# Attention B output projection deferred by one more batch: `project` split into four pieces, `normal` and `expand` made separate steps, schedule and epilogue reworked

A Trainium2 kernel in raw Bass, reviewed for correctness before it was run.

## The reference

~~~python
import numpy as np
import jax
import jax.numpy as jnp
def _softmax(x, axis=-1):
    return jax.nn.softmax(x, axis=axis)
def _gelu(x):
    return jax.nn.gelu(x, approximate=True)
def _silu(x):
    return jax.nn.silu(x)
def _sigmoid(x):
    return jax.nn.sigmoid(x)
def _layernorm(x, axis=-1, eps=1e-05):
    m = jnp.mean(x, axis=axis, keepdims=True)
    v = jnp.var(x, axis=axis, keepdims=True)
    return (x - m) / jnp.sqrt(v + eps)
def _scatter_add(tgt, idx, src, axis=0):
    return tgt.at[idx].add(src)
def _segment_sum(src, seg, n):
    return jax.ops.segment_sum(src, seg, n)
kernel_name = 'mk_hybrid_d1_jaxref_r8_58bbe9'
def setup_inputs(seed: int=0):
    np.random.seed(seed)
    _w = jnp.asarray
    def _L0_attn_a_setup():
        import jax, jax.numpy as jnp
        import numpy as np
        D_MODEL = 128
        N_HEADS = 16
        D_HEAD = 64
        BATCH = 4
        SEQ = 256
        NEG = -1000000000.0
        key = jax.random.key(seed)
        k1, k2, k3, k4, k5 = jax.random.split(key, 5)
        x = jax.random.normal(k1, (BATCH, SEQ, D_MODEL), dtype=jnp.float32)
        std = 0.02
        wq = jax.random.normal(k2, (N_HEADS, D_HEAD, D_MODEL), dtype=jnp.float32) * std
        wk = jax.random.normal(k3, (N_HEADS, D_HEAD, D_MODEL), dtype=jnp.float32) * std
        wv = jax.random.normal(k4, (N_HEADS, D_HEAD, D_MODEL), dtype=jnp.float32) * std
        wo = jax.random.normal(k5, (D_MODEL, N_HEADS * D_HEAD), dtype=jnp.float32) * std
        return {'x': x, 'wq': wq, 'wk': wk, 'wv': wv, 'wo': wo}
    _L0_attn_a_in = _L0_attn_a_setup()
    def _L0_attn_b_setup():
        import jax, jax.numpy as jnp
        import numpy as np
        N_HEADS = 16
        key = jax.random.key(seed)
        k_x, k_q, k_k, k_v, k_o = jax.random.split(key, 5)
        N, S, D = (8, 512, 128)
        scale = 0.02
        return {'x': jax.random.normal(k_x, (N, S, D), dtype=jnp.float32), 'Wq': jax.random.normal(k_q, (D, D), dtype=jnp.float32) * scale, 'Wk': jax.random.normal(k_k, (D, D), dtype=jnp.float32) * scale, 'Wv': jax.random.normal(k_v, (D, D), dtype=jnp.float32) * scale, 'Wo': jax.random.normal(k_o, (D, D), dtype=jnp.float32) * scale, 'bo': jnp.zeros((D,), dtype=jnp.float32)}
    _L0_attn_b_in = _L0_attn_b_setup()
    def _L0_ffn_setup():
        import jax, jax.numpy as jnp
        import numpy as np
        B, T, D = (8, 512, 128)
        NUM_SLOTS = 64
        TOP_K = 8
        DQ = D // 4
        DH = D // 2
        def _forward(x, slot_init, w1, b1, w2, b2, tau, Wih, Whh, bih, bhh, wq, bq, wk, bk, wv, bv, ln_g, ln_b, wvp, bvp, wo, bo):
            Bx, Tx, Dx = x.shape
            S = jnp.broadcast_to(slot_init[None], (Bx, NUM_SLOTS, Dx)).astype(x.dtype)
            slot_mean = jnp.broadcast_to(S.mean(axis=1, keepdims=True), (Bx, Tx, Dx))
            ctx = jnp.concatenate([x, slot_mean], axis=-1)
            h = jax.nn.gelu(ctx @ w1 + b1, approximate=False)
            route_logits = (h @ w2 + b2) / (jnp.abs(tau) + 0.1)
            topk_vals, topk_idx = jax.lax.top_k(route_logits, TOP_K)
            topk_w = jax.nn.softmax(topk_vals, axis=-1)
            alpha = (jax.nn.one_hot(topk_idx, NUM_SLOTS, dtype=x.dtype) * topk_w[..., None]).sum(axis=-2)
            slot_input = jnp.einsum('bts,btd->bsd', alpha, x)
            denom = alpha.sum(axis=1) + 1e-08
            si = slot_input / denom[..., None]
            gi = si @ Wih.T + bih
            gh = S @ Whh.T + bhh
            i_r, i_z, i_n = jnp.split(gi, 3, axis=-1)
            h_r, h_z, h_n = jnp.split(gh, 3, axis=-1)
            r = jax.nn.sigmoid(i_r + h_r)
            z = jax.nn.sigmoid(i_z + h_z)
            n = jnp.tanh(i_n + r * h_n)
            S_new = (1.0 - z) * n + z * S
            q = S_new @ wq + bq
            k = S_new @ wk + bk
            v = S_new @ wv + bv
            scale = DQ ** (-0.5)
            attn = jax.nn.softmax(jnp.einsum('bsq,btq->bst', q, k) * scale, axis=-1)
            S_comm = jnp.einsum('bst,btd->bsd', attn, v)
            y = S_new + S_comm
            mu = y.mean(axis=-1, keepdims=True)
            var = y.var(axis=-1, keepdims=True)
            y = (y - mu) * jax.lax.rsqrt(var + 1e-05) * ln_g + ln_b
            slot_values = y @ wvp + bvp
            out = jnp.einsum('bts,bsd->btd', alpha, slot_values)
            return out @ wo + bo
        key = jax.random.key(seed)
        ks = jax.random.split(key, 24)
        n = lambda k, shp, s=0.02: jax.random.normal(k, shp, dtype=jnp.float32) * s
        return {'x': jax.random.normal(ks[0], (B, T, D), dtype=jnp.float32), 'slot_init': n(ks[1], (NUM_SLOTS, D)), 'w1': n(ks[2], (2 * D, DH)), 'b1': jnp.zeros((DH,)), 'w2': n(ks[3], (DH, NUM_SLOTS)), 'b2': jnp.zeros((NUM_SLOTS,)), 'tau': jnp.ones((1,)), 'Wih': n(ks[4], (3 * D, D)), 'Whh': n(ks[5], (3 * D, D)), 'bih': jnp.zeros((3 * D,)), 'bhh': jnp.zeros((3 * D,)), 'wq': n(ks[6], (D, DQ)), 'bq': jnp.zeros((DQ,)), 'wk': n(ks[7], (D, DQ)), 'bk': jnp.zeros((DQ,)), 'wv': n(ks[8], (D, D)), 'bv': jnp.zeros((D,)), 'ln_g': jnp.ones((D,)), 'ln_b': jnp.zeros((D,)), 'wvp': n(ks[9], (D, D)), 'bvp': jnp.zeros((D,)), 'wo': n(ks[10], (D, D)), 'bo': jnp.zeros((D,))}
    _L0_ffn_in = _L0_ffn_setup()
    _d = {'L0_attn_a_x': _L0_attn_a_in['x'], 'L0_attn_a_wq': _L0_attn_a_in['wq'], 'L0_attn_a_wk': _L0_attn_a_in['wk'], 'L0_attn_a_wv': _L0_attn_a_in['wv'], 'L0_attn_a_wo': _L0_attn_a_in['wo'], 'L0_attn_b_Wq': _L0_attn_b_in['Wq'], 'L0_attn_b_Wk': _L0_attn_b_in['Wk'], 'L0_attn_b_Wv': _L0_attn_b_in['Wv'], 'L0_attn_b_Wo': _L0_attn_b_in['Wo'], 'L0_attn_b_bo': _L0_attn_b_in['bo'], 'L0_ffn_slot_init': _L0_ffn_in['slot_init'], 'L0_ffn_w1': _L0_ffn_in['w1'], 'L0_ffn_b1': _L0_ffn_in['b1'], 'L0_ffn_w2': _L0_ffn_in['w2'], 'L0_ffn_b2': _L0_ffn_in['b2'], 'L0_ffn_tau': _L0_ffn_in['tau'], 'L0_ffn_Wih': _L0_ffn_in['Wih'], 'L0_ffn_Whh': _L0_ffn_in['Whh'], 'L0_ffn_bih': _L0_ffn_in['bih'], 'L0_ffn_bhh': _L0_ffn_in['bhh'], 'L0_ffn_wq': _L0_ffn_in['wq'], 'L0_ffn_bq': _L0_ffn_in['bq'], 'L0_ffn_wk': _L0_ffn_in['wk'], 'L0_ffn_bk': _L0_ffn_in['bk'], 'L0_ffn_wv': _L0_ffn_in['wv'], 'L0_ffn_bv': _L0_ffn_in['bv'], 'L0_ffn_ln_g': _L0_ffn_in['ln_g'], 'L0_ffn_ln_b': _L0_ffn_in['ln_b'], 'L0_ffn_wvp': _L0_ffn_in['wvp'], 'L0_ffn_bvp': _L0_ffn_in['bvp'], 'L0_ffn_wo': _L0_ffn_in['wo'], 'L0_ffn_bo': _L0_ffn_in['bo']}
    _x0 = _d['L0_attn_a_x']
    _d['L0_attn_a_x'] = jax.random.normal(jax.random.fold_in(jax.random.key(seed), 1), (16, 256, 128), dtype=_x0.dtype)
    del _x0
    return _d
def reference(L0_attn_a_x, L0_attn_a_wq, L0_attn_a_wk, L0_attn_a_wv, L0_attn_a_wo, L0_attn_b_Wq, L0_attn_b_Wk, L0_attn_b_Wv, L0_attn_b_Wo, L0_attn_b_bo, L0_ffn_slot_init, L0_ffn_w1, L0_ffn_b1, L0_ffn_w2, L0_ffn_b2, L0_ffn_tau, L0_ffn_Wih, L0_ffn_Whh, L0_ffn_bih, L0_ffn_bhh, L0_ffn_wq, L0_ffn_bq, L0_ffn_wk, L0_ffn_bk, L0_ffn_wv, L0_ffn_bv, L0_ffn_ln_g, L0_ffn_ln_b, L0_ffn_wvp, L0_ffn_bvp, L0_ffn_wo, L0_ffn_bo):
    def _L0_attn_a_ref(x, wq, wk, wv, wo):
        import jax, jax.numpy as jnp
        import numpy as np
        D_MODEL = 128
        N_HEADS = 16
        D_HEAD = 64
        BATCH = 4
        SEQ = 256
        NEG = -1000000000.0
        b, s, _ = x.shape
        scale = jnp.sqrt(jnp.asarray(D_HEAD, x.dtype))
        q = jnp.einsum('bsd,hed->bhse', x, wq)
        k = jnp.einsum('bsd,hed->bhse', x, wk)
        v = jnp.einsum('bsd,hed->bhse', x, wv)
        scores = jnp.einsum('bhse,bhte->bhst', q, k) / scale
        causal_mask = jnp.triu(jnp.ones((s, s), dtype=bool), k=1)
        scores = jnp.where(causal_mask, jnp.asarray(NEG, scores.dtype), scores)
        weights = jax.nn.softmax(scores, axis=-1)
        heads = jnp.einsum('bhst,bhte->bhse', weights, v)
        concat = heads.transpose(0, 2, 1, 3).reshape(b, s, N_HEADS * D_HEAD)
        return concat @ wo.T
    def _L0_attn_b_ref(x, Wq, Wk, Wv, Wo, bo):
        import jax, jax.numpy as jnp
        import numpy as np
        N_HEADS = 16
        N, S, D = x.shape
        H = N_HEADS
        hd = D // H
        q = (x @ Wq.T).reshape(N, S, H, hd).transpose(0, 2, 1, 3)
        k = (x @ Wk.T).reshape(N, S, H, hd).transpose(0, 2, 1, 3)
        v = (x @ Wv.T).reshape(N, S, H, hd).transpose(0, 2, 1, 3)
        att = jnp.einsum('nqhd,nkhd->nhqk', q, k)
        att = jax.nn.softmax(att / jnp.sqrt(jnp.asarray(hd, x.dtype)), axis=3)
        out = jnp.einsum('nhqk,nkhd->nqhd', att, v).reshape(N, S, D)
        return out @ Wo.T + bo
    def _L0_ffn_ref(x, slot_init, w1, b1, w2, b2, tau, Wih, Whh, bih, bhh, wq, bq, wk, bk, wv, bv, ln_g, ln_b, wvp, bvp, wo, bo):
        import jax, jax.numpy as jnp
        import numpy as np
        B, T, D = (8, 512, 128)
        NUM_SLOTS = 64
        TOP_K = 8
        DQ = D // 4
        DH = D // 2
        def _forward(x, slot_init, w1, b1, w2, b2, tau, Wih, Whh, bih, bhh, wq, bq, wk, bk, wv, bv, ln_g, ln_b, wvp, bvp, wo, bo):
            Bx, Tx, Dx = x.shape
            S = jnp.broadcast_to(slot_init[None], (Bx, NUM_SLOTS, Dx)).astype(x.dtype)
            slot_mean = jnp.broadcast_to(S.mean(axis=1, keepdims=True), (Bx, Tx, Dx))
            ctx = jnp.concatenate([x, slot_mean], axis=-1)
            h = jax.nn.gelu(ctx @ w1 + b1, approximate=False)
            route_logits = (h @ w2 + b2) / (jnp.abs(tau) + 0.1)
            topk_vals, topk_idx = jax.lax.top_k(route_logits, TOP_K)
            topk_w = jax.nn.softmax(topk_vals, axis=-1)
            alpha = (jax.nn.one_hot(topk_idx, NUM_SLOTS, dtype=x.dtype) * topk_w[..., None]).sum(axis=-2)
            slot_input = jnp.einsum('bts,btd->bsd', alpha, x)
            denom = alpha.sum(axis=1) + 1e-08
            si = slot_input / denom[..., None]
            gi = si @ Wih.T + bih
            gh = S @ Whh.T + bhh
            i_r, i_z, i_n = jnp.split(gi, 3, axis=-1)
            h_r, h_z, h_n = jnp.split(gh, 3, axis=-1)
            r = jax.nn.sigmoid(i_r + h_r)
            z = jax.nn.sigmoid(i_z + h_z)
            n = jnp.tanh(i_n + r * h_n)
            S_new = (1.0 - z) * n + z * S
            q = S_new @ wq + bq
            k = S_new @ wk + bk
            v = S_new @ wv + bv
            scale = DQ ** (-0.5)
            attn = jax.nn.softmax(jnp.einsum('bsq,btq->bst', q, k) * scale, axis=-1)
            S_comm = jnp.einsum('bst,btd->bsd', attn, v)
            y = S_new + S_comm
            mu = y.mean(axis=-1, keepdims=True)
            var = y.var(axis=-1, keepdims=True)
            y = (y - mu) * jax.lax.rsqrt(var + 1e-05) * ln_g + ln_b
            slot_values = y @ wvp + bvp
            out = jnp.einsum('bts,bsd->btd', alpha, slot_values)
            return out @ wo + bo
        return _forward(x, slot_init, w1, b1, w2, b2, tau, Wih, Whh, bih, bhh, wq, bq, wk, bk, wv, bv, ln_g, ln_b, wvp, bvp, wo, bo)
    x = L0_attn_a_x
    x = x + _L0_attn_a_ref(_layernorm(x, axis=-1), L0_attn_a_wq, L0_attn_a_wk, L0_attn_a_wv, L0_attn_a_wo)
    x = x + _L0_ffn_ref(_layernorm(x, axis=-1), L0_ffn_slot_init, L0_ffn_w1, L0_ffn_b1, L0_ffn_w2, L0_ffn_b2, L0_ffn_tau, L0_ffn_Wih, L0_ffn_Whh, L0_ffn_bih, L0_ffn_bhh, L0_ffn_wq, L0_ffn_bq, L0_ffn_wk, L0_ffn_bk, L0_ffn_wv, L0_ffn_bv, L0_ffn_ln_g, L0_ffn_ln_b, L0_ffn_wvp, L0_ffn_bvp, L0_ffn_wo, L0_ffn_bo)
    x = x + _L0_attn_b_ref(_layernorm(x, axis=-1), L0_attn_b_Wq, L0_attn_b_Wk, L0_attn_b_Wv, L0_attn_b_Wo, L0_attn_b_bo)
    x = x + _L0_ffn_ref(_layernorm(x, axis=-1), L0_ffn_slot_init, L0_ffn_w1, L0_ffn_b1, L0_ffn_w2, L0_ffn_b2, L0_ffn_tau, L0_ffn_Wih, L0_ffn_Whh, L0_ffn_bih, L0_ffn_bhh, L0_ffn_wq, L0_ffn_bq, L0_ffn_wk, L0_ffn_bk, L0_ffn_wv, L0_ffn_bv, L0_ffn_ln_g, L0_ffn_ln_b, L0_ffn_wvp, L0_ffn_bvp, L0_ffn_wo, L0_ffn_bo)
    return x
_drawn_inputs = setup_inputs
def setup_inputs(seed=0):
    import zlib
    import numpy as np
    out = dict(_drawn_inputs(seed))
    spreads = {'L0_attn_b_bo': (0.0, 0.1),
     'L0_ffn_b1': (0.0, 0.8),
     'L0_ffn_b2': (0.0, 0.8),
     'L0_ffn_bih': (0.0, 0.1),
     'L0_ffn_bhh': (0.0, 0.354),
     'L0_ffn_bq': (0.0, 2.0),
     'L0_ffn_bk': (0.0, 2.0),
     'L0_ffn_bv': (0.0, 0.1),
     'L0_ffn_ln_g': (1.0, 0.6),
     'L0_ffn_ln_b': (0.0, 0.8),
     'L0_ffn_bvp': (0.0, 0.1),
     'L0_ffn_bo': (0.0, 0.1)}
    factors = {'L0_attn_a_wq': 8.0,
     'L0_attn_a_wk': 8.0,
     'L0_attn_b_Wq': 8.0,
     'L0_attn_b_Wk': 8.0,
     'L0_attn_b_Wv': 4.706,
     'L0_attn_b_Wo': 4.579,
     'L0_ffn_slot_init': 8.0,
     'L0_ffn_w1': 8.0,
     'L0_ffn_w2': 8.0,
     'L0_ffn_Wih': 5.427,
     'L0_ffn_Whh': 8.0,
     'L0_ffn_wq': 64.0,
     'L0_ffn_wk': 34.231,
     'L0_ffn_wv': 5.589}
    for name, (base, spread) in spreads.items():
        noise = np.random.default_rng([zlib.crc32(name.encode()), seed]).standard_normal(out[name].shape)
        drawn = base * np.exp(spread * noise) if base else spread * noise
        out[name] = jnp.asarray(drawn.astype(out[name].dtype))
    for name, factor in factors.items():
        out[name] = (out[name] * factor).astype(out[name].dtype)
    return out
~~~

## The kernel before

This version passed the check below.

Parts that the change does not touch are left out, as marked.

~~~python
import concourse.bass as bass
from concourse import mybir
from contextlib import ExitStack
import numpy as np
F32 = mybir.dt.float32
F16 = mybir.dt.float16
BF16 = mybir.dt.bfloat16
ACT = mybir.ActivationFunctionType
ALU = mybir.AluOpType
X_AXIS = mybir.AxisListType.X
NB, SEQ, D = 16, 256, 128
NT = NB * SEQ // 128
QT = SEQ // 128
H = 16
EA = 64
EB = D // H
GA = H // 4
NS, TOPK, DQ, DH = 64, 8, D // 4, D // 2
EPS = 1e-5
V_UP = 32.0
CHUNKS = 2
CB = NB // CHUNKS
CT = CB * QT
PAIRS = CB // 2
MASKED = -1e30
TAKEN = -3e38
W = EA + 1
ROLLS = H // 2
HV = 10
TB = 8
class Chain:
# ... lines 32 to 37 left out
    def enter(self, trip, per):
        self.looped, self.before, self.per = trip * per, self.count, per
    def leave(self, trips):
        assert self.count - self.before == self.per, (self.count - self.before, self.per)
        self.looped, self.count = 0, self.before + trips * self.per
def a_steps(first=False, last=False):
    steps = []
    for g in range(GA):
        prepare = not (last and g == GA - 1)
        def put(cond, *new):
            steps.extend((kind, g, n) for kind, n in new if cond)
        put(True, ("exps", 0))
        put(prepare, ("qk", 0))
        put(True, ("exps", 1))
        put(prepare, ("qk", 1))
        put(True, ("exps", 2))
        put(g == 1 and not first, ("project", 0))
        put(prepare, ("max", 0), ("v", 0), ("max", 1))
        put(True, ("pv", 0))
        put(prepare, ("max", 2))
        put(True, ("pv", 1))
        put(not (first and g == 0), ("turn", 0))
        put(g == 1 and not last, ("norm", 0))
        put(g == 2 and not last, ("apply", 0), ("xt", 0))
        put(prepare, ("maxrow", 0))
        put(True, ("normal", 0))
    return steps
def b_steps(par, first=False, ahead=True, ahead2=True):
    one, two = ahead, ahead2
    steps = []
    def put(cond, *names):
        if cond:
            steps.extend((n[0], par, n[1]) if isinstance(n, tuple) else (n, par, 0) for n in names)
    put(True, "soft")
    put(one, "v", ("roll", 0), ("roll", 1))
    put(not first, ("gather", 1))
    put(one, ("roll", 2))
    put(not first, "expand")
    put(True, "sumexp")
    put(one, ("roll", 3))
    put(True, ("weigh", 0), ("weigh", 1))
    put(one, ("roll", 4), ("dots", 0))
    put(not first, "project")
    put(one, ("roll", 5))
    put(two, "norm")
    put(True, ("weigh", 2))
    put(one, ("roll", 6), ("flip", 0))
    put(two, "apply", "xt")
    put(not first, "add")
    put(one, ("roll", 7))
    put(two, "qk")
    put(one, ("dots", 1))
    put(True, ("gather", 0))
    put(one, ("flip", 1))
    return steps
A_PROLOGUE = [("norm", 3, 0), ("apply", 3, 0), ("xt", 3, 0), ("qk", 3, 0), ("qk", 3, 1), ("v", 3, 0),
              ("max", 3, 0), ("max", 3, 1), ("max", 3, 2), ("maxrow", 3, 0)]
A_EPILOGUE = [("turn", 0, 0), ("project", 0, 0)]
B_PROLOGUE = [("norm", 0, 0), ("apply", 0, 0), ("xt", 0, 0), ("qk", 0, 0), ("v", 1, 0)]
for m in range(ROLLS):
    B_PROLOGUE += [("roll", 1, m)] + ([("dots", 1, m // 4)] if m % 4 == 3 else [])
B_PROLOGUE += [("flip", 1, 0), ("flip", 1, 1), ("norm", 1, 0), ("apply", 1, 0), ("xt", 1, 0), ("qk", 1, 0)]
B_EPILOGUE = [("gather", 0, 1), ("expand", 0, 0), ("project", 0, 0), ("add", 0, 0)]
R_STEPS = ("qk", "v", "turn", "project", "xt", "maxrow")
def fills_of(steps):
    return [s for s in steps if s[0] in R_STEPS]
A_PLAN = [(A_PROLOGUE, -1, None), (a_steps(first=True), 0, None), (a_steps(), 1, NB - 2),
          (a_steps(last=True), NB - 1, None), (A_EPILOGUE, NB, None)]
B_PLAN = [(B_PROLOGUE, -1, None), (b_steps(0, first=True) + b_steps(1), 0, None),
          (b_steps(0) + b_steps(1), 1, NB // 2 - 2),
          (b_steps(0, ahead2=False) + b_steps(1, ahead=False, ahead2=False), NB // 2 - 1, None),
          (B_EPILOGUE, NB // 2, None)]
class Fill:
    def __init__(self, number, looped, former):
        self.bank, self.count, self.former = number % 2, number + 1 + looped, former
def run_plan(eng, plan, do, chain=None, per=0):
    number, history = 0, []
    for steps, index, trips in plan:
        mine = fills_of(steps)
        if trips:
            assert len(mine) % 2 == 0 and [f[0] for f in history[-2:]] == mine[-2:]
            with eng.Fori(0, trips) as i:
                if chain:
                    chain.enter(i, per)
                past, k = [(f, index - 1 + i) for f in mine[-2:]], 0
                for step in steps:
                    fill = None
                    if step[0] in R_STEPS:
                        fill = Fill(number + k, i * len(mine), past[-2])
                        past.append((step, index + i))
                        k += 1
                    do(step, index + i, fill)
            if chain:
                chain.leave(trips)
            history += [(f, index + trips - 1) for f in mine]
            number += trips * len(mine)
        else:
            for step in steps:
                fill = None
                if step[0] in R_STEPS:
                    fill = Fill(number, 0, history[-2] if len(history) >= 2 else None)
                    history.append((step, index))
                    number += 1
                do(step, index, fill)
WEIGHTS = ["ident", "identb", "mask_q", "mask_k", "onehot", "roll", "heads", "rowmask",
           "a_wqk", "a_wv", "a_wo", "b_wqkv", "b_wo", "b_bo", "slot", "slot_t", "w1a", "w1b", "b1", "w2b", "tau",
           "wih_t", "whh_t", "bih", "bhh", "wq", "bq", "wk", "bk", "wv", "bv", "ln_g", "ln_b", "wvp", "wvp_t",
           "bvp", "wo", "bo"]
def build(nc, x_in, w_in, out):
    ctx = ExitStack()
    with ctx:
        def sb(name, shape, dt=F32, stage=ctx):
            return stage.enter_context(nc.sbuf_tensor(name, shape, dt))
        def sem(name):
            return ctx.enter_context(nc.semaphore(name))
        w = {n: sb("w_" + n, list(w_in[n].shape), w_in[n].dtype) for n in WEIGHTS}
        ident, identb = w["ident"], w["identb"]
        ones = sb("ones", [128, 128])
        a_wqk_h, a_wqk_l = sb("a_wqk_h", [128, 8, 2, 128], F16), sb("a_wqk_l", [128, 8, 2, 128], F16)
        a_wv_h, a_wv_l = sb("a_wv_h", [128, H * EA], F16), sb("a_wv_l", [128, H * EA], F16)
# ... lines 158 to 165 left out
        X = sb("X", [128, NT, D])
# ... lines 167 to 203 left out
        b_st = sb("b_st", [128, 2, 2 * SEQ])
        b_v = sb("b_v", [128, 2, QT, 2 * H, EB])
        b_e = sb("b_e", [128, 2, QT, H, H])
        b_m, b_rs = sb("b_m", [128, QT, H]), sb("b_rs", [128, 2, QT, H])
        b_w8 = sb("b_w8", [128, QT, H, EB, H])
        b_s = sb("b_s", [128, 2, QT, H * EB])
        b_o = sb("b_o", [128, QT, H, EB])
        b_ox = sb("b_ox", [128, QT, EB, H, TB])
        PS = [ctx.enter_context(nc.psum_tensor(f"PS{i}", [128, 512], F32)) for i in range(8)]
        R, T, M, O = PS[0:2], PS[2:4], PS[4:6], PS[6:8]
# ... lines 214 to 218 left out
        def mm3(pe, dst, ah, al, bh, bl, start, stop):
            pe.matmul(dst, ah, bh, start=start, stop=False, skip_group_check=True)
            pe.matmul(dst, ah, bl, start=False, stop=False, skip_group_check=True)
            return pe.matmul(dst, al, bh, start=False, stop=stop, skip_group_check=True)
        def wait(eng, semaphore, value):
            if not (isinstance(value, int) and value <= 0):
                eng.wait_ge(semaphore, value)
        def norm_stats(dve, link, X, tile, n):
            for t in range(n):
                ins = dve.bn_stats(stats[:, t, :], X[:, bass.ds(tile + t, 1), :].rearrange("p a d -> p (a d)"))
            link(ins)
            dve.memset(gate[:, :], 0.0)
            for t in range(n):
                ins = dve.bn_aggr(mv[:, t, :], stats[:, t, :])
            return ins
        def norm_rstd(pool, link, n):
            link(pool.tensor_tensor(veps[:, 0:n], mv[:, 0:n, 1], eps[:, 0:n], ALU.add))
            return pool.tensor_tensor(rstd[:, 0:n], veps[:, 0:n], minus_half[:, 0:n], ALU.pow)
        def norm_apply(dve, X, tile, n, dst):
            for t in range(n):
                ins = dve.tensor_scalar(dst[:, t, 0:D], X[:, bass.ds(tile + t, 1), :].rearrange("p a d -> p (a d)"),
                                        mv[:, t, 0:1], rstd[:, t:t + 1], ALU.subtract, ALU.mult)
            return ins
        a_filled = sem("a_filled")
        a_stats, a_rstd, a_normed = sem("a_stats"), sem("a_rstd"), sem("a_normed")
# ... lines 244 to 248 left out
        def a_read(step, b):
            kind, g, j = step
            u = GA * b + g
            return {"qk": (a_lo, 2 * (u + 1) + j + 1), "v": (a_values, u + 2), "maxrow": (a_maxrow, u + 2),
                    "turn": (a_turned, u), "project": (a_added, b), "xt": (a_xl, b + 2)}[kind]
        def bank3(g, j):
            return (3 * g + j) % 2
        a_even = sem("a_even")
        def evens(u, exps):
            return 2 * u + exps + 1
        def a_tensor(pe):
            def do(step, b, fill):
# ... lines 261 to 263 left out
                if fill:
                    dst = R[fill.bank]
                    if fill.former:
                        wait(pe, *a_read(*fill.former))
                if kind == "xt":
                    pe.wait_ge(a_normed, b + 2)
# ... lines 270 to 287 left out
                elif kind == "max":
                    m = 3 * (u + 1) + j
                    wait(pe, a_maxed, m - 1)
                    if j == 0:
                        pe.wait_ge(a_hi, 2 * (u + 1) + 2)
# ... lines 293 to 312 left out
                elif kind == "maxrow":
                    pe.wait_ge(a_maxed, 3 * (u + 1) + 3)
                    for t in range(QT):
                        ins = pe.transpose(RB16[fill.bank][0:4, t * 128:(t + 1) * 128], a_nm[:, nx, t, :],
                                           identb[:, :])
                    ins.then_inc(a_filled, 1)
                elif kind == "exps":
                    n = 3 * u + j
                    wait(pe, a_exped, n - 1)
                    if j == 0:
                        pe.wait_ge(a_lo, 2 * u + 2)
                    dst = T[bank3(g, j)]
                    heads, wd, q0, k0 = ((j, j + 2), 256, 0, 0) if j < 2 else ((0, 2, 1, 3), 128, 128, 128)
                    for i, h in enumerate(heads):
                        p, keys, qs = slice(64 * (h % 2), 64 * (h % 2) + 64), slice(k0, k0 + 128), slice(q0, 256)
                        if i == 2:
                            ins.then_inc(a_even, 1)
                            pe.matmul(dst[:, :], identb[:, :], w["mask_k"][:, :, :], start=False, stop=False,
                                      skip_group_check=True)
                            pe.wait_ge(a_even, evens(u, 1))
                        ins = mm3(pe, dst[:, i * wd:(i + 1) * wd],
                            a_qk_h[p, me, h // 2, 1, keys], a_qk_l[p, me, h // 2, 1, keys],
                            a_qk_h[p, me, h // 2, 0, qs], a_qk_l[p, me, h // 2, 0, qs], i == 0, False)
                    if j < 2:
                        pe.matmul(dst[:, :].rearrange("p (h q) -> p h q", h=2)[:, :, 0:128], identb[:, :],
                                  w["mask_k"][:, 0:2, :], start=False, stop=False, skip_group_check=True)
                    if j == 0:
                        pe.wait_ge(a_maxrow, u + 1)
                    for i, h in enumerate(heads):
                        ins = pe.matmul(dst[:, i * wd:(i + 1) * wd], w["onehot"][:, h, :], a_nmt[:, me, q0:256],
                                        start=False, stop=i == len(heads) - 1, skip_group_check=True)
                    ins.then_inc(a_exp_mm, 1)
                elif kind == "pv":
                    q = j
                    if q == 0:
                        pe.wait_ge(a_values, u + 1)
                        wait(pe, a_normal, u)
                    pe.wait_ge(a_exped, 3 * u + 2 + q)
                    for h in range(4):
# ... lines 352 to 357 left out
                elif kind == "turn":
# ... lines 359 to 364 left out
                    ins.then_inc(a_filled, 1)
                elif kind == "project":
                    pe.wait_ge(a_turned, GA * b)
                    for t in range(QT):
# ... lines 369 to 373 left out
        def a_scalar(act):
            def do(step, b, fill):
                kind, g, j = step
                u = GA * b + g
                me, nx = g % 2, (g + 1) % 2
                if kind in ("xt", "qk", "v", "turn"):
                    act.wait_ge(a_filled, fill.count)
                    src = R[fill.bank]
                if kind == "xt":
                    act.activation(xh[:, :], src[:, 0:SEQ], ACT.Copy).then_inc(a_xh, 1)
                elif kind == "qk":
                    act.activation(a_qk_h[:, nx, j, :, :].rearrange("p z t -> p (z t)"), src[:, :],
                                   ACT.Copy).then_inc(a_hi, 1)
# ... lines 387 to 398 left out
        def a_vector(dve, chain):
            link = chain.link
            def do(step, b, fill):
# ... lines 402 to 406 left out
                elif kind == "apply":
                    dve.wait_ge(a_rstd, b + 2)
                    norm_apply(dve, X, (b + 1) * QT, QT, xn).then_inc(a_normed, 1)
                elif kind == "xt":
                    dve.wait_ge(a_xh, b + 2)
                    dve.tensor_tensor(xl[:, :], R[fill.bank][:, 0:SEQ], xh[:, :], ALU.subtract).then_inc(a_xl, 1)
                elif kind == "qk":
                    dve.wait_ge(a_hi, 2 * (u + 1) + j + 1)
                    dve.tensor_tensor(a_qk_l[:, nx, j, :, :].rearrange("p z t -> p (z t)"), R[fill.bank][:, :],
                                      a_qk_h[:, nx, j, :, :].rearrange("p z t -> p (z t)"),
                                      ALU.subtract).then_inc(a_lo, 1)
# ... lines 418 to 422 left out
                elif kind == "maxrow":
                    dve.wait_ge(a_filled, fill.count)
                    dve.tensor_copy(a_nmt[:, nx, :], RB16[fill.bank][0:4, 0:SEQ]).then_inc(a_maxrow, 1)
                elif kind == "normal":
                    dve.wait_ge(a_pv, 2 * u + 2)
                    for q in range(QT):
# ... lines 429 to 435 left out
                    ins.then_inc(a_normal, 1)
                elif kind == "project":
                    dve.wait_ge(a_filled, fill.count)
                    xb = X[:, bass.ds((b - 1) * QT, QT), :]
                    dve.tensor_tensor(xb, R[fill.bank][:, 0:SEQ].rearrange("p (t d) -> p t d", t=QT), xb,
                                      ALU.add).then_inc(a_added, 1)
            run_plan(dve, A_PLAN, do, chain, 1 + GA)
            dve.wait_ge(a_added, NB)
        def a_gpsimd(pool, chain):
            def do(step, b, fill):
                if step[0] == "norm":
                    pool.wait_ge(a_stats, b + 2)
                    norm_rstd(pool, chain.link, QT).then_inc(a_rstd, 1)
            run_plan(pool, A_PLAN, do, chain, 1)
        b_filled = sem("b_filled")
        b_stats, b_rstd, b_normed = sem("b_stats"), sem("b_rstd"), sem("b_normed")
        b_xh, b_xl, b_hi, b_lo, b_values = sem("b_xh"), sem("b_xl"), sem("b_hi"), sem("b_lo"), sem("b_values")
        b_rolled, b_multiplied, b_dotted = sem("b_rolled"), sem("b_multiplied"), sem("b_dotted")
        b_shifted, b_exped, b_weighed, b_normal = sem("b_shifted"), sem("b_exped"), sem("b_weighed"), sem("b_normal")
        b_raised, b_flipped = sem("b_raised"), sem("b_flipped")
        b_gathered, b_expanded, b_added = sem("b_gathered"), sem("b_expanded"), sem("b_added")
        def rolled_values(par, t, h0, n):
            v = b_v[:, par, t, h0:h0 + 1, 0:1]
            return bass.AP(v.tensor, v.offset, [list(v.ap[0]), [EB, n], [1, EB], [EB, H]])
        def rolled_exps(par, t, h0, n):
            x = b_e[:, par, t, 0:1, h0:h0 + 1]
            return bass.AP(x.tensor, x.offset, [list(x.ap[0]), [1, n], [0, EB], [H, H]])
        def b_read(step, i):
            kind, par, j = step
            b = 2 * i + par
            return {"qk": (b_lo, b + 3), "v": (b_values, b + 2), "project": (b_added, b), "xt": (b_xl, b + 3)}[kind]
        def b_tensor(pe):
            def do(step, i, fill):
                kind, par, j = step
                b = 2 * i + par
                nx = 1 - par
                if fill:
                    dst = R[fill.bank]
                    if fill.former:
                        wait(pe, *b_read(*fill.former))
                if kind == "xt":
                    pe.wait_ge(b_normed, b + 3)
                    for t in range(QT):
                        ins = pe.transpose(dst[:, t * 128:(t + 1) * 128], xn[:, t, :], ident[:, :])
                    ins.then_inc(b_filled, 1)
                elif kind == "qk":
                    pe.wait_ge(b_xl, b + 3)
                    for z in range(2):
                        ins = mm3(pe, dst[:, z * SEQ:(z + 1) * SEQ], b_w_h[:, z, :], b_w_l[:, z, :],
                                  xh[:, :], xl[:, :], z == 0, z == 1)
                    ins.then_inc(b_filled, 1)
                elif kind == "v":
                    for t in range(QT):
                        tok = slice(t * 128, t * 128 + 128)
                        ins = mm3(pe, dst[:, t * 128:(t + 1) * 128], xh[:, tok], xl[:, tok],
                                  b_w_h[:, 2, :], b_w_l[:, 2, :], t == 0, t == 1)
                    ins.then_inc(b_filled, 1)
                elif kind == "roll":
                    m = ROLLS * (b + 1) + j
                    if j == 0:
                        pe.wait_ge(b_lo, b + 2)
                    wait(pe, b_multiplied, m - 1)
                    for e in range(2):
                        pe.matmul(T[j % 2][:, e * SEQ:(e + 1) * SEQ], w["roll"][:, 2 * j + e, :], b_kh[:, nx, :],
                                  start=e == 0, stop=False, skip_group_check=True)
                        ins = pe.matmul(T[j % 2][:, e * SEQ:(e + 1) * SEQ], w["roll"][:, 2 * j + e, :], b_kl[:, nx, :],
                                        start=False, stop=e == 1, skip_group_check=True)
                    ins.then_inc(b_rolled, 1)
                elif kind == "dots":
                    pe.wait_ge(b_multiplied, ROLLS * (b + 1) + 4 * j + 4)
                    wait(pe, b_raised, 2 * b + j + 1)
                    for n in range(4):
                        ins = pe.matmul(M[j][32 * n:32 * n + 32, :], w["heads"][:, :],
                                        b_prod[:, 4 * j + n, :, :].rearrange("p e t -> p (e t)"), start=True, stop=True)
                    ins.then_inc(b_dotted, 1)
                elif kind == "flip":
                    pe.wait_ge(b_raised, 2 * (b + 1) + j + 1)
                    if j == 0:
                        wait(pe, b_shifted, b)
                    for t in range(QT):
                        for e in range(2):
                            ins = pe.matmul(O[nx][:, t * 256 + 128 * j:t * 256 + 128 * j + 128]
                                            .rearrange("p (n e h) -> p n e h", n=4, e=2)[:, :, e, :],
                                            b_st[:, j, e * SEQ + t * 128:e * SEQ + t * 128 + 128],
                                            ident[:, :].rearrange("p (n h) -> p n h", n=4)[:, :, 0:H],
                                            start=True, stop=True)
                    ins.then_inc(b_flipped, 1)
                elif kind == "project":
                    pe.wait_ge(b_expanded, b)
                    for t in range(QT):
                        for e in range(EB):
                            pe.matmul(dst[:, t * 128:(t + 1) * 128], b_ox[:, t, e, :, :].rearrange("p h r -> p (h r)"),
                                      w["b_wo"][:, e, :], start=e == 0, stop=False)
                        ins = pe.matmul(dst[:, t * 128:(t + 1) * 128], ones[0:1, :], w["b_bo"][:, :],
                                        start=False, stop=True)
                    ins.then_inc(b_filled, 1)
            run_plan(pe, B_PLAN, do)
        def b_scalar(act):
            def do(step, i, fill):
                kind, par, j = step
                b = 2 * i + par
                if kind in ("xt", "qk", "v"):
                    act.wait_ge(b_filled, fill.count)
                    src = R[fill.bank]
                if kind == "xt":
                    act.activation(xh[:, :], src[:, 0:SEQ], ACT.Copy).then_inc(b_xh, 1)
                elif kind == "qk":
                    act.activation(b_qt[:, par, :], src[:, 0:SEQ], ACT.Copy)
                    act.activation(b_kh[:, par, :], src[:, SEQ:2 * SEQ], ACT.Copy).then_inc(b_hi, 1)
                elif kind == "v":
                    wait(act, b_weighed, 3 * b)
                    for n in range(2):
                        ins = act.activation(b_v[:, 1 - par, :, n * H:(n + 1) * H, :].rearrange("p t h e -> p t (h e)"),
                                             src[:, 0:SEQ].rearrange("p (t c) -> p t c", t=QT), ACT.Copy)
                    ins.then_inc(b_values, 1)
                elif kind == "dots":
                    act.wait_ge(b_dotted, 2 * (b + 1) + j + 1)
                    act.activation(b_st[:, j, :], M[j][:, :], ACT.Copy).then_inc(b_raised, 1)
                elif kind == "soft":
                    act.wait_ge(b_shifted, b + 1)
                    act.activation(b_e[:, par, :, :, :], b_e[:, par, :, :, :], ACT.Exp, scale=EB ** -0.5).then_inc(b_exped, 1)
                elif kind == "expand":
                    act.wait_ge(b_normal, b)
                    for r in range(TB):
                        for t in range(QT):
                            ins = act.activation(b_ox[:, t, :, :, r], b_o[:, t, :, :].rearrange("p h e -> p e h"),
                                                 ACT.Copy, scale=w["rowmask"][:, r:r + 1])
                    ins.then_inc(b_expanded, 1)
            run_plan(act, B_PLAN, do)
        def b_vector(dve, chain):
            link, bank = chain.link, [None]
            def do(step, i, fill):
                kind, par, j = step
# ... lines 569 to 571 left out
                elif kind == "apply":
                    dve.wait_ge(b_rstd, b + 3)
                    norm_apply(dve, X, (b + 2) * QT, QT, xn).then_inc(b_normed, 1)
                elif kind == "xt":
                    dve.wait_ge(b_xh, b + 3)
                    dve.tensor_tensor(xl[:, :], R[fill.bank][:, 0:SEQ], xh[:, :], ALU.subtract).then_inc(b_xl, 1)
                elif kind == "qk":
                    dve.wait_ge(b_hi, b + 3)
                    dve.tensor_tensor(b_kl[:, par, :], R[fill.bank][:, SEQ:2 * SEQ], b_kh[:, par, :],
                                      ALU.subtract).then_inc(b_lo, 1)
                elif kind == "roll":
                    dve.wait_ge(b_rolled, ROLLS * (b + 1) + j + 1)
                    if j % 4 == 0:
                        wait(dve, b_dotted, 2 * b + j // 4 + 1)
                    dve.tensor_tensor(b_prod[:, j, :, :], T[j % 2][:, :].rearrange("p (e t) -> p e t", e=2),
                                      b_qt[:, 1 - par, :].unsqueeze(1).to_broadcast([128, 2, SEQ]),
# ... lines 588 to 591 left out
                    for t in range(QT):
                        ins = dve.tensor_reduce(b_m[:, t, :], sc[:, t, :, :].rearrange("p s h -> p h s"), X_AXIS, ALU.max)
                    link(ins)
                    for t in range(QT):
                        ins = dve.tensor_tensor(b_e[:, par, t, :, :], sc[:, t, :, :],
                                                b_m[:, t, :].unsqueeze(1).to_broadcast([128, H, H]), ALU.subtract)
                    ins.then_inc(b_shifted, 1)
                elif kind == "sumexp":
                    dve.wait_ge(b_exped, b + 1)
                    for t in range(QT):
                        ins = dve.tensor_reduce(b_rs[:, par, t, :], b_e[:, par, t, :, :].rearrange("p s h -> p h s"),
                                                X_AXIS, ALU.add)
                    link(ins)
                    link(dve.reciprocal(b_rs[:, par, :, :].rearrange("p t h -> p (t h)"),
                                        b_rs[:, par, :, :].rearrange("p t h -> p (t h)")))
                elif kind == "weigh" and j == 0:
                    dve.wait_ge(b_values, b + 1)
                    link(dve.tensor_tensor(b_w8[:, 0, 0:HV, :, :], rolled_values(par, 0, 0, HV),
                                           rolled_exps(par, 0, 0, HV), ALU.mult))
                elif kind == "gather":
                    dve.wait_ge(b_weighed, 3 * b if j else 3 * b + 1)
                    ins = dve.tensor_reduce(b_s[:, par ^ j, j, :], b_w8[:, j, :, :, :].rearrange("p h e s -> p (h e) s"),
                                            X_AXIS, ALU.add)
                    if j == 1:
                        link(ins)
                    else:
                        ins.then_inc(b_gathered, 1)
                elif kind == "expand":
                    dve.tensor_tensor(b_o[:, :, :, :].rearrange("p t h e -> p (t h) e"),
                                      b_s[:, 1 - par, :, :].rearrange("p t (h e) -> p (t h) e", e=EB),
                                      b_rs[:, 1 - par, :, :].rearrange("p t h -> p (t h)").unsqueeze(2)
                                      .to_broadcast([128, QT * H, EB]), ALU.mult).then_inc(b_normal, 1)
                elif kind == "project":
                    bank[0] = R[fill.bank], fill.count
                elif kind == "add":
                    projected, count = bank[0]
                    dve.wait_ge(b_filled, count)
                    for t in range(QT):
                        for m in range(QT):
                            xb = X[64 * t:64 * t + 64, bass.ds((b - 1) * QT + m, 1), :].rearrange("p a d -> p (a d)")
                            ins = dve.tensor_tensor(xb, projected[64 * m:64 * m + 64, t * 128:(t + 1) * 128], xb,
                                                    ALU.add)
                    ins.then_inc(b_added, 1)
            run_plan(dve, B_PLAN, do, chain, 2 * 6)
            dve.wait_ge(b_added, NB)
        def b_gpsimd(pool, chain):
            def do(step, i, fill):
                kind, par, j = step
                b = 2 * i + par
                if kind == "norm":
                    pool.wait_ge(b_stats, b + 3)
                    norm_rstd(pool, chain.link, QT).then_inc(b_rstd, 1)
                elif kind == "weigh":
                    t, heads = ((0, range(HV, H)), (1, range(0, H // 2)), (1, range(H // 2, H)))[j]
                    if j == 0:
                        pool.wait_ge(b_exped, b + 1)
                        pool.wait_ge(b_values, b + 1)
                        wait(pool, b_gathered, b)
                    elif j == 1:
                        wait(pool, b_normal, b)
                    for h in heads:
                        ins = pool.tensor_tensor(b_w8[:, t, h, :, :],
                                                 b_v[:, par, t, h:h + H, :].rearrange("p s e -> p e s"),
                                                 b_e[:, par, t, :, h].unsqueeze(1).to_broadcast([128, EB, H]), ALU.mult)
                    ins.then_inc(b_weighed, 1)
            run_plan(pool, B_PLAN, do, chain, 2)
        f = {n: sem("f_" + n) for n in (
            "stats", "rstd", "normed", "xt_mm", "xt_ev", "h_mm", "gelu", "logit_mm", "shifted", "logit_exp",
# ... lines 660 to 664 left out
        OUT_BANKS = (6, 7, 0, 1)
        def f_order(t):
            b, q = divmod(t, QT)
            return (b // 2) * 4 + q * 2 + b % 2
        def f_tensor(pe, rep):
            with pe.Fori(0, CHUNKS) as c:
# ... lines 671 to 713 left out
                for p in range(PAIRS):
                    pe.matmul(PS[2][:, p * 128:(p + 1) * 128], f_sn[:, p * 128:(p + 1) * 128], w["wv"][:, :],
                              start=True, stop=False)
                    ins = pe.matmul(PS[2][:, p * 128:(p + 1) * 128], ones[0:1, :], w["bv"][:, :],
                                    start=False, stop=True)
                ins.then_inc(f["qkv_mm"], 1)
                pe.wait_ge(f["q"], k)
# ... lines 721 to 733 left out
                for p in range(PAIRS):
                    sl = slice(p * 128, (p + 1) * 128)
                    pe.matmul(PS[3][:, sl], f_pt[:, sl], f_v[:, p, :], start=True, stop=False)
                    ins = pe.matmul(PS[3][:, sl], f_sn[:, sl], ident[:, :], start=False, stop=True)
                ins.then_inc(f["y_mm"], 1)
                pe.wait_ge(f["y"], k)
# ... lines 740 to 743 left out
                for p in range(PAIRS):
                    sl = slice(p * 128, (p + 1) * 128)
                    pe.matmul(PS[5][:, sl], f_yt[:, sl], wcomb[:, :], start=True, stop=False)
                    ins = pe.matmul(PS[5][:, sl], ones[0:1, :], crow[:, :], start=False, stop=True)
                ins.then_inc(f["so_mm"], 1)
                pe.wait_ge(f["so"], k)
                for n in range(4):
                    pp, par = divmod(n, 2)
                    for m in range(4):
                        p, q = 2 * pp + m // 2, m % 2
# ... lines 754 to 790 left out
        def f_vector(dve, rep, chain):
# ... lines 792 to 795 left out
            with dve.Fori(0, CHUNKS) as c:
# ... lines 797 to 839 left out
                link(dve.scalar_tensor_tensor(f_t[:, :].rearrange("p (b s) -> p b s", s=NS),
                                              f_r[:, :].rearrange("p (b s) -> p b s", s=NS), 1.0,
                                              hn_half[:, :].unsqueeze(1).to_broadcast([128, CB, NS]), ALU.add, ALU.mult))
                dve.tensor_tensor(f_n[:, :], PS[5][:, :], f_t[:, :], ALU.add).then_inc(f["n_in"], 1)
                dve.wait_ge(f["n_tanh"], k)
                link(dve.tensor_tensor(f_t[:, :].rearrange("p (b s) -> p b s", s=NS),
                                       w["slot_t"][:, :].unsqueeze(1).to_broadcast([128, CB, NS]),
                                       f_n[:, :].rearrange("p (b s) -> p b s", s=NS), ALU.subtract))
                link(dve.scalar_tensor_tensor(f_zg[:, :], f_zg[:, :], 1.0, f_t[:, :], ALU.add, ALU.mult))
                dve.scalar_tensor_tensor(f_sn[:, :], f_zg[:, :], 0.5, f_n[:, :], ALU.mult, ALU.add).then_inc(f["new"], 1)
                dve.wait_ge(f["qkv_mm"], k)
                dve.tensor_scalar(f_k[:, :], PS[7][0:DQ, :], w["bk"][:, :], None, ALU.add)
# ... lines 852 to 879 left out
                for n in range(4):
# ... lines 881 to 883 left out
                    dve.tensor_tensor(xs, PS[OUT_BANKS[n]][:, :].rearrange("p (a e) -> p a e", a=2), xs,
                                      ALU.add).then_inc(f["added"], 1)
            chain.leave(CHUNKS)
            dve.wait_ge(f["added"], (rep + 1) * CHUNKS * (CT // 4))
# ... lines 888 to 930 left out
        def _(dve):
# ... lines 932 to 953 left out
            dve.tensor_tensor(cmid[:, :], PS[2][:, 0:1], w["bvp"][:, :], ALU.add)
            dve.tensor_scalar(wcomb[:, :], PS[3][:, 0:128], w["ln_g"][:, :], None, ALU.mult).then_inc(set_ev, 1)
            dve.wait_ge(set_mm, 2)
            dve.tensor_tensor(c1[:, :], PS[4][0:DH, 0:1], w["b1"][:, :], ALU.add)
            dve.tensor_tensor(crow[:, :], PS[5][0:1, 0:128], w["bo"][:, :], ALU.add).then_inc(dve_set, 1)
            dve.wait_ge(dve_set, 1)
            a_vector(dve, chain)
# ... lines 961 to 1003 left out
def kernel(**inputs):
# ... lines 1005 to 1039 left out
    x_in = nc.dram_tensor("x_dram", list(x.shape), F32, kind="ExternalInput").ap()
    w_in = {}
    for name in WEIGHTS:
        a = np.ascontiguousarray(arrays[name])
        feeds[name + "_dram"] = a
        w_in[name] = nc.dram_tensor(name + "_dram", list(a.shape), mybir.dt.from_np(a.dtype), kind="ExternalInput").ap()
    out = nc.dram_tensor("out_dram", list(x.shape), F32, kind="ExternalOutput").ap()
# ... lines 1047 to 1052 left out
~~~

## The change

The change takes the output projection of the second attention layer off the critical path. Step b still normalises batch b-1 on the Vector engine, but the Scalar engine now expands it late in the step. The Tensor engine projects batch b-2 in four pieces placed between the roll matmuls, and the residual add moves to b-2 as well. The epilogue drains the two batches still in flight, and the waits on `b_expanded` and `b_added` are shifted to match.

~~~diff
--- before.py
+++ after.py
@@ -61,33 +61,35 @@
         put(g == 2 and not last, ("apply", 0), ("xt", 0))
         put(prepare, ("maxrow", 0))
         put(True, ("normal", 0))
     return steps
-def b_steps(par, first=False, ahead=True, ahead2=True):
+def b_steps(par, former=True, before=True, ahead=True, ahead2=True):
     one, two = ahead, ahead2
     steps = []
     def put(cond, *names):
         if cond:
             steps.extend((n[0], par, n[1]) if isinstance(n, tuple) else (n, par, 0) for n in names)
     put(True, "soft")
     put(one, "v", ("roll", 0), ("roll", 1))
-    put(not first, ("gather", 1))
+    put(before, "project")
+    put(former, ("gather", 1))
     put(one, ("roll", 2))
-    put(not first, "expand")
+    put(before, ("projects", 1))
+    put(former, "normal")
     put(True, "sumexp")
     put(one, ("roll", 3))
+    put(before, ("projects", 2), ("projects", 3))
     put(True, ("weigh", 0), ("weigh", 1))
-    put(one, ("roll", 4), ("dots", 0))
-    put(not first, "project")
-    put(one, ("roll", 5))
+    put(one, ("roll", 4), ("dots", 0), ("roll", 5))
+    put(before, "add")
     put(two, "norm")
     put(True, ("weigh", 2))
     put(one, ("roll", 6), ("flip", 0))
     put(two, "apply", "xt")
-    put(not first, "add")
     put(one, ("roll", 7))
     put(two, "qk")
     put(one, ("dots", 1))
+    put(former, "expand")
     put(True, ("gather", 0))
     put(one, ("flip", 1))
     return steps
 A_PROLOGUE = [("norm", 3, 0), ("apply", 3, 0), ("xt", 3, 0), ("qk", 3, 0), ("qk", 3, 1), ("v", 3, 0),
@@ -96,15 +98,19 @@
 B_PROLOGUE = [("norm", 0, 0), ("apply", 0, 0), ("xt", 0, 0), ("qk", 0, 0), ("v", 1, 0)]
 for m in range(ROLLS):
     B_PROLOGUE += [("roll", 1, m)] + ([("dots", 1, m // 4)] if m % 4 == 3 else [])
 B_PROLOGUE += [("flip", 1, 0), ("flip", 1, 1), ("norm", 1, 0), ("apply", 1, 0), ("xt", 1, 0), ("qk", 1, 0)]
-B_EPILOGUE = [("gather", 0, 1), ("expand", 0, 0), ("project", 0, 0), ("add", 0, 0)]
+B_EPILOGUE = []
+for par in range(2):
+    B_EPILOGUE += [("project", par, 0)] + [("projects", par, m) for m in range(1, 4)] + [("add", par, 0)]
+    if par == 0:
+        B_EPILOGUE += [("gather", par, 1), ("normal", par, 0), ("expand", par, 0)]
 R_STEPS = ("qk", "v", "turn", "project", "xt", "maxrow")
 def fills_of(steps):
     return [s for s in steps if s[0] in R_STEPS]
 A_PLAN = [(A_PROLOGUE, -1, None), (a_steps(first=True), 0, None), (a_steps(), 1, NB - 2),
           (a_steps(last=True), NB - 1, None), (A_EPILOGUE, NB, None)]
-B_PLAN = [(B_PROLOGUE, -1, None), (b_steps(0, first=True) + b_steps(1), 0, None),
+B_PLAN = [(B_PROLOGUE, -1, None), (b_steps(0, former=False, before=False) + b_steps(1, before=False), 0, None),
           (b_steps(0) + b_steps(1), 1, NB // 2 - 2),
           (b_steps(0, ahead2=False) + b_steps(1, ahead=False, ahead2=False), NB // 2 - 1, None),
           (B_EPILOGUE, NB // 2, None)]
 class Fill:
@@ -462,10 +468,11 @@
             return bass.AP(x.tensor, x.offset, [list(x.ap[0]), [1, n], [0, EB], [H, H]])
         def b_read(step, i):
             kind, par, j = step
             b = 2 * i + par
-            return {"qk": (b_lo, b + 3), "v": (b_values, b + 2), "project": (b_added, b), "xt": (b_xl, b + 3)}[kind]
+            return {"qk": (b_lo, b + 3), "v": (b_values, b + 2), "project": (b_added, b - 1), "xt": (b_xl, b + 3)}[kind]
         def b_tensor(pe):
+            bank = [None]
             def do(step, i, fill):
                 kind, par, j = step
                 b = 2 * i + par
                 nx = 1 - par
@@ -519,17 +526,21 @@
                                             b_st[:, j, e * SEQ + t * 128:e * SEQ + t * 128 + 128],
                                             ident[:, :].rearrange("p (n h) -> p n h", n=4)[:, :, 0:H],
                                             start=True, stop=True)
                     ins.then_inc(b_flipped, 1)
-                elif kind == "project":
-                    pe.wait_ge(b_expanded, b)
-                    for t in range(QT):
-                        for e in range(EB):
-                            pe.matmul(dst[:, t * 128:(t + 1) * 128], b_ox[:, t, e, :, :].rearrange("p h r -> p (h r)"),
-                                      w["b_wo"][:, e, :], start=e == 0, stop=False)
-                        ins = pe.matmul(dst[:, t * 128:(t + 1) * 128], ones[0:1, :], w["b_bo"][:, :],
-                                        start=False, stop=True)
-                    ins.then_inc(b_filled, 1)
+                elif kind in ("project", "projects"):
+                    if kind == "project":
+                        pe.wait_ge(b_expanded, b - 1)
+                        bank[0] = dst
+                    t, half = divmod(j, 2)
+                    out_t = bank[0][:, t * 128:(t + 1) * 128]
+                    for e in range(half * EB // 2, (half + 1) * EB // 2):
+                        pe.matmul(out_t, b_ox[:, t, e, :, :].rearrange("p h r -> p (h r)"), w["b_wo"][:, e, :],
+                                  start=e == 0, stop=False)
+                    if half:
+                        ins = pe.matmul(out_t, ones[0:1, :], w["b_bo"][:, :], start=False, stop=True)
+                    if j == 3:
+                        ins.then_inc(b_filled, 1)
             run_plan(pe, B_PLAN, do)
         def b_scalar(act):
             def do(step, i, fill):
                 kind, par, j = step
@@ -615,9 +626,10 @@
                     if j == 1:
                         link(ins)
                     else:
                         ins.then_inc(b_gathered, 1)
-                elif kind == "expand":
+                elif kind == "normal":
+                    wait(dve, b_expanded, b - 1)
                     dve.tensor_tensor(b_o[:, :, :, :].rearrange("p t h e -> p (t h) e"),
                                       b_s[:, 1 - par, :, :].rearrange("p t (h e) -> p (t h) e", e=EB),
                                       b_rs[:, 1 - par, :, :].rearrange("p t h -> p (t h)").unsqueeze(2)
                                       .to_broadcast([128, QT * H, EB]), ALU.mult).then_inc(b_normal, 1)
@@ -627,9 +639,9 @@
                     projected, count = bank[0]
                     dve.wait_ge(b_filled, count)
                     for t in range(QT):
                         for m in range(QT):
-                            xb = X[64 * t:64 * t + 64, bass.ds((b - 1) * QT + m, 1), :].rearrange("p a d -> p (a d)")
+                            xb = X[64 * t:64 * t + 64, bass.ds((b - 2) * QT + m, 1), :].rearrange("p a d -> p (a d)")
                             ins = dve.tensor_tensor(xb, projected[64 * m:64 * m + 64, t * 128:(t + 1) * 128], xb,
                                                     ALU.add)
                     ins.then_inc(b_added, 1)
             run_plan(dve, B_PLAN, do, chain, 2 * 6)
~~~

## The check

The check is the build for the chip, then a run in the instruction-level simulator with its race detector on. The run must end, and the outputs must be finite and agree with the reference within bounds. The ways it can end:

A. it passes
B. a data race: two accesses to the same memory (SBUF, PSUM or DRAM) that nothing orders, a PSUM bank conflict among them
C. a semaphore race: a wait that different increments can meet, or an increment or clear that is not ordered with a wait and can change what the wait sees
D. deadlock or hang: instructions wait on each other for ever, whether the build finds the cycle, the simulator stops, or the run times out
E. NaN or inf turns up in an output or on the way
F. wrong values: finite, but they differ from the reference by more than the check allows
G. a read of memory that was never written or still holds another tile's data, or an access out of bounds
H. the build refuses the kernel: no space, an operand or instruction that the hardware rules do not allow, or a check of the builder such as low-precision accumulation
I. the chip stops the program with an error

## The review, before the run

Notation: b = 2i + par, running 0 to 15 in the steps, with 16 and 17 in the epilogue.

**Counts.**
- `expand` first runs at b=1, so `b_expanded` reads b after step b. `project` waits for `b - 1`, which is the expansion of batch b-2. Correct.
- `add` first runs at b=2 and increments to b-1. `"project": (b_added, b - 1)` and the row index `(b - 2) * QT + m` agree with that. Adds at b=2..17 make 16, so `dve.wait_ge(b_added, NB)` is met.
- `b_normal` still reaches b in step b, after `gather 1`. Pool's `wait(pool, b_normal, b)` therefore still protects `b_w8[:, 1]`.
- Vector chain links stay at six per step, since neither `normal` nor `expand` links.

**R banks.**
- The prologue has 5 fills and trip 0 now has 6. The loop has 8 per trip, ending `xt`, `qk` as the history does, so the assert in `run_plan` holds.
- `projects` is not in `R_STEPS`. No fill falls between `project` and `("projects", 3)`, so `bank[0]` stays valid.
- The single `b_filled` increment moves to j=3, and fill order is kept.
- In the tail, `project` at b=14, 15, 16, 17 takes banks 0, 1, 0, 1. All are reachable.

**Accumulation.** e runs 0..3 then 4..7 plus the bias for each t. The `start` for t=1 comes after t=0 is complete. The Trainium skill's PSUM page says such a start clears written-bits over the bank and not data, so t=0 survives. The rolls in between use the T banks.

**b_o (single buffer).** `normal` overwrites it after `wait(dve, b_expanded, b - 1)`, so the previous expansion has finished reading. Safe. No cycle: Scalar reaches `expand` of step b-1 without needing anything from Vector's step b.

**b_ox (single buffer), least trusted.** In step b the Tensor engine reads b_ox (batch b-2) in `project`/`projects`, and Scalar overwrites it (batch b-1) in `expand`. The only wait written at the overwrite is `act.wait_ge(b_normal, b)`. Vector signals that from `normal`, which precedes `add` in the step list, so it does not show that the projection of step b is complete. Protection must come from Scalar's other waits.
- b=2..13: Scalar first passes `xt`, waiting for a `b_filled` count past this projection, and `dots 1`. Safe.
- b=14 (`ahead2=False`): `xt` is gone, but `dots 1` waits for `b_dotted` 32. The Tensor engine issues that after `projects 3`. Safe.
- b=15 (`ahead=False, ahead2=False`): `v`, `dots`, `xt` and `qk` are all gone. Scalar runs only `soft` (`b_shifted` 16) and `expand` (`b_normal` 15).
  - `b_shifted` 16 follows `flip 1` of step 14, which precedes `project` 15 in Tensor order.
  - `b_normal` 15 follows `gather 1` (`b_weighed` 45) and `b_expanded` 14. Neither involves `project` 15.
- b=16, epilogue: `add` stands before `normal`, so projection → add → normal → expand is ordered. Safe.

At b=15 the two sides are plainly concurrent. `b_expanded` = 14 releases both the 18 projection matmuls and Vector's `normal`. Scalar needs only one `soft` plus that short multiply before writing `b_ox[:, t, :, :, r]`, while later pieces still read it. The Trainium skill's Architecture page says engines are ordered only by semaphores, and none connects these two. The old code was covered because its projection preceded `add` in the step, and the next `expand` came behind that `add` in Vector order. A wait for the projection's `b_filled` before `expand` would close the hole.

**Other.** Shapes, dtypes and arithmetic are unchanged. If the overlap were not reported, batch 13's output would mix in values of batch 14.

Chances: A 6, B 86, C 1, D 2, E 0, F 3, G 1, H 1, I 0.
Forecast: B

## The result

The version failed with a data race.

~~~text
RaceCondition: Single-core race (core 0)
WRITE(b_ox) without proper synchronization with prior op READ(b_ox) which is PE instruction #7021, but this WRITE is only synchronized with PE instructions through #7020.
Prior Instruction I-4880 :  PE Matmult wait:S[b_expanded]>=14 out=[dt.float32@PS1_set:[[512, 128], [1, 128]]] in=[dt.float32@w_b_wo_set:[[1024, 128], [1, 128]], dt.float32@b_ox_set:[[2048, 128], [1, 128]]] start_tensor_calc=True stop_tensor_calc=False tile_size=(128, 128) tile_position=(0, 0) 
Current Instruction I-898 : ACT Activation wait:S[b_normal]>=15 out=[dt.float32@b_ox_set:[[2048, 128], [8, 128]]] in=[dt.float32@b_o_set:[[256, 128], [1, 8], [8, 16]], 0, dt.float32@w_rowmask_set:[[8, 128], [1, 1]], 0] func=ActivationFunctionType.Copy 
~~~

## The repair

A later version passed the same check. Against the failing version:

~~~diff
--- before.py
+++ after.py
@@ -561,18 +561,19 @@
                     ins.then_inc(b_values, 1)
                 elif kind == "dots":
                     act.wait_ge(b_dotted, 2 * (b + 1) + j + 1)
                     act.activation(b_st[:, j, :], M[j][:, :], ACT.Copy).then_inc(b_raised, 1)
                 elif kind == "soft":
                     act.wait_ge(b_shifted, b + 1)
                     act.activation(b_e[:, par, :, :, :], b_e[:, par, :, :, :], ACT.Exp, scale=EB ** -0.5).then_inc(b_exped, 1)
                 elif kind == "expand":
                     act.wait_ge(b_normal, b)
+                    wait(act, b_added, b - 1)
                     for r in range(TB):
                         for t in range(QT):
                             ins = act.activation(b_ox[:, t, :, :, r], b_o[:, t, :, :].rearrange("p h e -> p e h"),
                                                  ACT.Copy, scale=w["rowmask"][:, r:r + 1])
                     ins.then_inc(b_expanded, 1)
             run_plan(act, B_PLAN, do)
         def b_vector(dve, chain):
             link, bank = chain.link, [None]
             def do(step, i, fill):
~~~

## Why

**The fault.** `b_ox` is a single buffer. After the change, two engines use it within one step b. The Tensor engine reads batch b-2 from it in `project` and `projects`. The Scalar engine overwrites it with batch b-1 in `expand`. The write's only explicit wait is `act.wait_ge(b_normal, b)`.

In the steps that `b_steps` lists, `b_normal` does not cover all of the reads. On the Vector engine the `project` step only stores `bank[0] = R[fill.bank], fill.count`. The engine then runs `gather 1` and `normal`, which increments `b_normal`. The wait on the projection, `dve.wait_ge(b_filled, count)`, sits in `add`, which comes later in the list. In the old order the projection of step b-1 was waited for by `add` of step b-1, ahead of the multiply of step b that released `expand`.

Most steps are saved by other Scalar waits:
- For b = 2 to 13, `xt` waits for a `b_filled` count beyond this projection.
- For b = 14, `dots 1` waits for `b_dotted` 32, which the Tensor engine raises after `("projects", 3)`.
- For b = 15, `ahead=False, ahead2=False` removes `v`, `xt`, `qk` and `dots`. Only `soft` and `expand` remain on Scalar.
- For b = 16, `add` stands before `normal` in `B_EPILOGUE`, so there the wait on `b_normal` does cover the reads.

**The message.** The read has `wait:S[b_expanded]>=14`. With `pe.wait_ge(b_expanded, b - 1)` that is b = 15, and `start_tensor_calc=True` marks a start matmul. Its output is `PS1`, that is `R[1]`. There are 5 prologue fills, 6 in trip 0 and 6 × 8 = 48 in the loop, which makes 59. The last trip's `v` is number 59, `project` of b = 14 is 60 and `project` of b = 15 is 61, so bank 1.

The write has `wait:S[b_normal]>=15`, the `expand` of b = 15. The write is ordered through PE #7020 and the read is #7021, so protection stops just short of the projection. That fits Tensor order, where `flip 1` of step 14 is the step before `project` of step 15. Scalar reaches that flip through `soft` and `b_shifted` 16. The Vector lines between `b_flipped` and `b_shifted` are partly left out, so the exact identity of #7020 is not counted out.

**The repair.** The one added line is `wait(act, b_added, b - 1)`. `add` first runs at b = 2 and increments once per step, so `b_added` reaches b-1 exactly when `add` of step b completes. That `add` has waited for the `b_filled` increment after `("projects", 3)`. The chain is all reads of `b_ox`, then `b_filled`, then `add`, then `expand`.

At b = 1 the value is 0 and `wait` emits nothing. At b = 16 it is 15, the count after that step's `add`. No cycle arises, because nothing that `add` of step b needs comes after `expand` of step b on the Scalar engine: of the expansions it needs those up to `b_expanded` b-1.

This is a cure and not a silencing. It is a real wait that holds the overwrite until the readers have finished. It is needed only at b = 15 but stands in every step from b = 2 to 16. The other printed lines of the repair are unchanged context.

**Not settled.** No output of the failing version is shown, so it is unknown whether the overlap would have altered values in the simulator. The repair waits for the residual add as well as for the projection. A wait on that projection's `b_filled` alone would be looser, and was not run.

## On a chip

Yes, it could do harm: Scalar may overwrite `b_ox` with batch 14 while the Tensor engine still projects batch 13, so batch 13's output would silently mix the two. This rests on the code and on the Trainium skill's Architecture page, which says engines run in parallel and are ordered only by semaphores. Nothing shown says how often the timing would meet.

## The review in hindsight

The review forecast B. It named the missing wait, and the pair of accesses and the step that the tool's message then pointed to.

What decided it was refusing to settle for the steady state. It listed which Scalar waits protect `b_ox` for b = 2 to 13, then b = 14, b = 15 and b = 16. It saw that at b = 15 "`v`, `dots`, `xt` and `qk` are all gone". Its bank prediction of 1 for `project` at b = 15 matches `PS1` in the message. Its account that order reaches only `flip 1` of step 14 fits "only synchronized with PE instructions through #7020".

Its suggested fix differs from the repair: it proposed the projection's `b_filled`, and the later version waits on `b_added`. The suggestion would order the same reads, but Scalar's `expand` is handed no fill, so it would have to remember the count as the Vector engine does in `bank[0]`.

## What to carry to other kernels

When a software pipeline is deepened by a stage, list for every single-buffered tile the wait that orders each overwrite after the last read. Do not credit a producer's signal that is raised before the consumer's completion is awaited. Where the order comes only as a by-product of waits for other work, repeat the check for the draining trips, in which those steps are switched off. Prefer an explicit wait at the overwrite that holds in every trip.
